# A change to a kernel

A Trainium2 kernel in raw Bass. Each change is traced through the code before it is run; then its result is given, and at the end why.

## The kernel

This version passes the check below. Parts that the changes do not touch are left out, as marked.

~~~python
from contextlib import ExitStack
import concourse.bass as bass
from concourse import mybir
F32 = mybir.dt.float32
F32R = mybir.dt.float32r
ALU = mybir.AluOpType
ACT = mybir.ActivationFunctionType
P = 128
EPS = 1e-5
DMA = 16
PACK = {}
_at = 0
# ... lines 13 to 17 left out
def build(nc, x, packed, win, xproj, dtproj, wout, w1, w2, ffn_b2, wg, wu, wd, out):
    B, L, DM = x.shape
    NE, _, FF = wg.shape
    NS = 16
    TOK = 512
    NCH = B * L // TOK
    NJ = TOK // P
    NB = TOK // L
    DI = win.shape[1] // 2
    NT = DI // P
# ... lines 28 to 38 stand in the diff
    DT0 = 2 * BC
    XP = DT0 + DTR
    x_view = x.rearrange("(c b) (h p) d -> c p (b h) d", b=NB, p=P)
    out_view = out.rearrange("(c b) (h p) d -> c p (b h) d", b=NB, p=P)
    with ExitStack() as ctx:
        def sb(name, shape, dt=F32):
            return ctx.enter_context(nc.sbuf_tensor(name, shape, dt))
        def ps(name, shape):
            return ctx.enter_context(nc.psum_tensor(name, shape, F32))
        def sem(name):
            return ctx.enter_context(nc.semaphore(name))
        par = sb("par", [P, PACKED])
        a_neg = sb("a_neg", [P, NT, NS])
        win_sb = sb("win_sb", [P, 2 * DI])
        xproj_sb = sb("xproj_sb", [P, NT, XP])
        dtproj_sb = sb("dtproj_sb", [XP, DI])
        wout_sb = sb("wout_sb", [P, NT, DM])
        w1_sb = sb("w1_sb", [P, FFT * P])
        w2_sb = sb("w2_sb", [P, FFT, DM])
        b2_rows = sb("b2_rows", [P, DM])
        wg_hi = sb("wg_hi", [P, NE, FF], F32R)
        wg_lo = sb("wg_lo", [P, NE, FF], F32R)
# ... lines 61 to 74 stand in the diff
        bcdt = sb("bcdt", [XP, TOK])
# ... lines 76 to 81 stand in the diff
        dA = sb("dA", [P, DA_RING, NT, NB, L])
# ... lines 83 to 101 stand in the diff
        ve = sb("ve", [P, 4, NJ])
        rstd = sb("rstd", [P, 4, NJ])
        ps_g = ps("ps_g", [P, GU_RING, TOK])
        ps_u = ps("ps_u", [P, GU_RING, TOK])
        ps_y = ps("ps_y", [P, TOK])
        ps_b = ps("ps_b", [P, TOK])
        ps_c = ps("ps_c", [P, TOK])
        ps_m = ps("ps_m", [P, TOK])
# ... lines 110 to 117 stand in the diff
        ln_var = [sem(f"ln_var{k}") for k in range(4)]
        ln_rstd = [sem(f"ln_rstd{k}") for k in range(4)]
        ln_done = [sem(f"ln_done{k}") for k in range(4)]
        aggr_held = sem("aggr_held")
        m_full, m_free = sem("m_full"), sem("m_free")
        xi_ready = sem("xi_ready")
        conv_taps = sem("conv_taps")
        xc_ready = sem("xc_ready")
        sp_abs = sem("sp_abs")
        sp_exps = sem("sp_exps")
        sp_logs = sem("sp_logs")
# ... lines 129 to 135 stand in the diff
        y_begun = sem("y_begun")
        y2_ready = sem("y2_ready")
        x1_ready = sem("x1_ready")
        x_hi_ready = sem("x_hi_ready")
        gu_full, silu_ready, hm_ready, down_done = (
            sem("gu_full"), sem("silu_ready"), sem("hm_ready"), sem("down_done"))
        yT_ready = sem("yT_ready")
        def wait(eng, s, value):
            if not (isinstance(value, int) and value <= 0):
# ... lines 145 to 155 stand in the diff
            before = sum(has(j, off) for j in range(-1, i) for _, _, off in M_USES)
            names = [n for _, n, off in M_USES if has(i, off)]
            return before + names.index(name) + 1
        ITER = list(range(-1, NCH + 2))
        def pipeline(eng, body):
            for i in ITER:
                if i < LOOP0 or i >= LOOP1:
                    body(i)
                elif i == LOOP0:
# ... lines 165 to 170 stand in the diff
            sp.dma_start(xf[:, :, :], x_view[0, :, :, :]).then_inc(xf_loaded, DMA)
            sp.dma_start(par[:, :], packed).then_inc(par_loaded, DMA)
            sp.dma_start(win_sb[:, :], win).then_inc(small_loaded, DMA)
            sp.dma_start(xproj_sb[:, :, :], xproj.rearrange("(k p) n -> p k n", p=P)).then_inc(small_loaded, DMA)
            sp.dma_start(dtproj_sb[DT0:XP, :], dtproj).then_inc(small_loaded, DMA)
            sp.dma_start(wout_sb[:, :, :], wout.rearrange("(k p) n -> p k n", p=P)).then_inc(small_loaded, DMA)
# ... lines 177 to 202 stand in the diff
            sp.wait_ge(stored, DMA * NCH)
        @block.tensor
        def _(pe):
            mm = nc.tensor.matmul
            def m_begin(i, name):
                wait(pe, m_free, m_count(i, name) - 1)
            def turn(dst, src):
# ... lines 210 to 224 stand in the diff
                r = k % GU_RING
                g = c * UNITS + k
                if k == 0:
                    wait(pe, m_free, m_count(c + 1, "turn3"))
                if isinstance(c, int) and c == 0 and f == 0 and e % 2 == 0:
                    pe.wait_ge(stage_lo, N_STAGE)
                wait(pe, hm_ready, g - GU_RING + 1)
                for bank, hi, lo in ((ps_g, wg_hi, wg_lo), (ps_u, wu_hi, wu_lo)):
                    cols = slice(f * P, (f + 1) * P)
                    mm(bank[:, r, :], hi[:, e, cols], x_hi[:, :], start=True, stop=False)
                    mm(bank[:, r, :], hi[:, e, cols], x_lo[:, :], start=False, stop=False)
                    last = mm(bank[:, r, :], lo[:, e, cols], x_hi[:, :], start=False, stop=True)
                last.then_inc(gu_full, 1)
            def down(c, k):
                e, f = divmod(k, FT)
                if k == 0:
                    wait(pe, yT_ready, c)
                    if isinstance(c, int) and c == 0:
                        pe.wait_ge(wd_loaded, DMA)
                    mm(ps_y[:, :], ident_r[:, :], x_hi[:, :], start=True, stop=False)
                    mm(ps_y[:, :], ident_r[:, :], x_lo[:, :], start=False, stop=False)
                wait(pe, hm_ready, c * UNITS + k + 1)
                mm(ps_y[:, :], wd_sb[:, e, f, :], hm[:, k % HM_RING, :], start=False,
                   stop=(k == UNITS - 1)).then_inc(down_done, 1)
            def misc(i, name):
                m_begin(i, name)
                if name in ("z0", "z1"):
                    t = int(name[1])
                    mm(ps_m[:, :], win_sb[:, DI + t * P:DI + (t + 1) * P], xnT[:, :],
                       start=True, stop=True).then_inc(m_full, 1)
                elif name in ("xi0", "xi1"):
                    if name == "xi0":
                        wait(pe, m_free, m_count(i, "turn1"))
                    t = int(name[2])
                    mm(ps_m[:, :], win_sb[:, t * P:(t + 1) * P], xnT[:, :],
                       start=True, stop=True).then_inc(m_full, 1)
                elif name == "turn1":
                    wait(pe, ln_done[0], i + 2)
                    turn(ps_m, xn1[:, :, :].rearrange("p j d -> p (j d)")).then_inc(m_full, 1)
                elif name == "x_proj":
                    wait(pe, xc_ready, 2 * (i + 2))
                    for t in range(NT):
                        last = mm(ps_m[0:XP, :], xproj_sb[:, t, :], xc[:, t, :], start=(t == 0), stop=(t == NT - 1))
                    last.then_inc(m_full, 1)
                elif name in ("dt0", "dt1"):
                    t = int(name[2])
                    wait(pe, m_free, m_count(i, "x_proj"))
                    mm(ps_m[:, :], dtproj_sb[DT0:XP, t * P:(t + 1) * P], bcdt[DT0:XP, :],
                       start=True, stop=True).then_inc(m_full, 1)
                elif name == "out_proj":
                    wait(pe, y2_ready, i)
                    for j in range(NJ):
                        for t in range(NT):
                            last = mm(ps_m[:, j * P:(j + 1) * P], y2[:, t, j * P:(j + 1) * P], wout_sb[:, t, :],
                                      start=(t == 0), stop=(t == NT - 1))
                    last.then_inc(m_full, 1)
                elif name in ("turn2", "turn3"):
                    k = int(name[4]) - 1
                    wait(pe, ln_done[k], i)
                    turn(ps_m, xn2[:, :, :].rearrange("p j d -> p (j d)")).then_inc(m_full, 1)
                elif name.startswith("ffn1_"):
                    t = int(name[5])
                    wait(pe, m_free, m_count(i, "turn2"))
                    mm(ps_m[:, :], w1_sb[:, t * P:(t + 1) * P], hT[:, :], start=True, stop=True).then_inc(m_full, 1)
                elif name == "ffn2":
                    wait(pe, m_free, m_count(i, "ffn1_3"))
                    for j in range(NJ):
                        for t in range(FFT):
                            last = mm(ps_m[:, j * P:(j + 1) * P], fh[:, t, j * P:(j + 1) * P], w2_sb[:, t, :],
                                      start=(t == 0), stop=(t == FFT - 1))
# ... lines 295 to 316 stand in the diff
        @block.scalar
        def _(act):
            fn = nc.scalar.activation
            def m_wait(i, name):
                act.wait_ge(m_full, m_count(i, name))
            def exps(c, n):
                g = c * NS + n
                wait(act, scanned, g - DA_RING + 1)
                for t in range(NT):
                    last = fn(dA[:, n % DA_RING, t, :, 1:L],
                              dt[:, t, :].rearrange("p (b l) -> p b l", b=NB)[:, :, 1:L],
                              ACT.Exp, scale=a_neg[:, t, n:n + 1])
                last.then_inc(dA_ready, 1)
            def burst(i, q):
                c, n0 = (i, (q + 1) * BURST) if q < 3 else (i + 1, 0)
                if q == 3:
# ... lines 333 to 341 stand in the diff
                g = c * UNITS + k
                act.wait_ge(gu_full, g + 1)
                wait(act, hm_ready, g - SG_RING + 1)
                fn(sg[:, k % SG_RING, :], ps_g[:, k % GU_RING, :], ACT.Silu).then_inc(silu_ready, 1)
            def copy_b(c, n):
                g = c * NS + n
                act.wait_ge(b_spread, g + 1)
                wait(act, w_ready, g - 1)
                fn(b_rep[:, n % 2, :], ps_b[:, :], ACT.Copy).then_inc(b_copied, 1)
            def begin_y(i):
                wait(act, y2_ready, i)
                for t in range(NT):
                    fn(y[:, t, :], xc[:, t, :], ACT.Copy, scale=col("D", t)).then_inc(y_begun, 1)
            def misc(i, name):
                m_wait(i, name)
                if name in ("z0", "z1"):
                    t = int(name[1])
                    wait(act, y2_ready, i)
                    fn(sz[:, t, :], ps_m[:, :], ACT.Silu).then_inc(m_free, 1)
                elif name == "turn1":
                    fn(xnT[:, :], ps_m[:, :], ACT.Identity, scale=col("g1"), bias=col("b1")).then_inc(m_free, 1)
                elif name in ("xi0", "xi1"):
                    t = int(name[2])
                    wait(act, sp_rest, 2 * (i + 1))
                    wait(act, u_ready, i + 1)
                    v = ps_m[:, :].rearrange("p (b l) -> p b l", b=NB)
                    fn(xi[:, t, :, TAPS - 1:], v, ACT.Copy).then_inc(xi_ready, 1)
                    fn(xc[:, t, :].rearrange("p (b l) -> p b l", b=NB), v, ACT.Copy,
                       scale=col("conv_w", TAPS * t + TAPS - 1)).then_inc(m_free, 1)
                elif name == "x_proj":
                    wait(act, bc_lo, i + 1)
                    fn(bcdt[:, :], ps_m[0:XP, :], ACT.Copy).then_inc(m_free, 1)
                elif name in ("dt0", "dt1"):
                    t = int(name[2])
                    if t == 0:
                        wait(act, dt_ready, i + 1)
                        if has(i, -1):
                            wait(act, m_full, m_count(i, "ffn2"))
                    fn(sp_exp[:, t, :], ps_m[:, :], ACT.Abs, bias=col("dt_b", t)).then_inc(sp_abs, 1)
                    fn(sp_relu[:, t, :], ps_m[:, :], ACT.Relu, bias=col("dt_b", t)).then_inc(m_free, 1)
                elif name == "turn2":
                    fn(hT[:, :], ps_m[:, :], ACT.Identity, scale=col("g2"), bias=col("b2")).then_inc(m_free, 1)
                elif name.startswith("ffn1_"):
                    t = int(name[5])
                    if t == 0 and has(i, 0):
                        wait(act, dt_ready, i + 1)
                    fn(fh[:, t, :], ps_m[:, :], ACT.Relu, bias=col("ffn_b1", t)).then_inc(m_free, 1)
# ... lines 389 to 439 stand in the diff
            def ln_stats(k, c, src):
                for j in range(NJ):
                    last = nc.vector.bn_stats(stats[:, k, j, :], src[:, j * P:(j + 1) * P])
                last.then_inc(ln_steps[k], 1)
                dve.wait_ge(ln_steps[k], 2 * c + 1)
                dve.sem_inc(aggr_held, 1)
                for j in range(NJ):
                    last = nc.vector.bn_aggr(mv[:, k, j, :], stats[:, k, j, :])
                last.then_inc(ln_steps[k], 1)
                dve.wait_ge(ln_steps[k], 2 * c + 2)
                ts(ve[:, k, :], mv[:, k, :, 1], EPS, None, ALU.add).then_inc(ln_var[k], 1)
            def ln_norm(k, c, dst, src):
                dve.wait_ge(ln_rstd[k], c + 1)
                for j in range(NJ):
# ... lines 454 to 459 stand in the diff
                g = i * NS + n
                dve.wait_ge(dA_ready, g + 1)
                dve.wait_ge(w_ready, g + 1)
                wait(dve, y_added, g)
# ... lines 464 to 469 stand in the diff
                dve.wait_ge(read_out, g + 1)
                if n == 0:
                    dve.wait_ge(y_begun, 2 * (i + 1))
                tt(y[:, :, :], y[:, :, :], h[:, :, :], ALU.add).then_inc(y_added, 1)
# ... lines 474 to 480 stand in the diff
                tt(flat(x1), flat(xb), ps_m[:, :], ALU.add).then_inc(m_free, 1)
                dve.wait_ge(m_free, m_count(i, "out_proj"))
                ln_stats(1, i - 1, flat(x1))
            def residual2(i):
                tt(flat(x1), flat(x1), flat(xb), ALU.add).then_inc(x1_ready, 1)
                dve.wait_ge(x1_ready, 3 * (i - 1) + 1)
                tt(x1[:, :, :], x1[:, :, :], b2_rows[:, :].unsqueeze(1).to_broadcast([P, NJ, DM]), ALU.add).then_inc(x1_ready, 2)
            def residual3(i):
                dve.wait_ge(x1_ready, 3 * i)
                dve.wait_ge(m_full, m_count(i, "ffn2"))
                tt(flat(x1), flat(x1), ps_m[:, :], ALU.add).then_inc(m_free, 1)
                dve.wait_ge(m_free, m_count(i, "ffn2"))
                ln_stats(2, i - 1, flat(x1))
            def conv(i, t):
                dve.wait_ge(m_free, m_count(i, f"xi{t}"))
                acc = xc[:, t, :].rearrange("p (b l) -> p b l", b=NB)
                for k in range(TAPS - 1):
                    if k:
                        dve.wait_ge(conv_taps, (TAPS - 1) * (2 * (i + 1) + t) + k)
                    stt(acc, xi[:, t, :, k:k + L], col("conv_w", TAPS * t + k), acc,
                        ALU.mult, ALU.add).then_inc(conv_taps, 1)
            def times(c, k):
                g = c * UNITS + k
                dve.wait_ge(silu_ready, g + 1)
                wait(dve, down_done, g - HM_RING + 1)
# ... lines 506 to 512 stand in the diff
            def body(i):
# ... lines 514 to 560 stand in the diff
            ts(a_neg[:, :, :], a_neg[:, :, :], -1.0, None, ALU.mult).then_inc(a_made, 1)
            pipeline(dve, body)
        @block.gpsimd
        def _(pool):
            tt = nc.gpsimd.tensor_tensor
            def rsqrt(k, c):
                pool.wait_ge(ln_var[k], c + 1)
                tt(rstd[:, k, :], ve[:, k, :], minus_half[:, :], ALU.pow).then_inc(ln_rstd[k], 1)
            def dbx(c, n):
                g = c * NS + n
                pool.wait_ge(b_copied, g + 1)
                wait(pool, scanned, g - W_RING + 1)
                if n == 0:
# ... lines 574 to 629 stand in the diff
           L0_ffn_Wg, L0_ffn_Wu, L0_ffn_Wd):
    import numpy as np
    import concourse.bacc as bacc
    from concourse.bass_utils import run_bass_kernel_spmd
    def channels(a, tail=1):
        a = np.asarray(a).reshape(-1, P, tail)
# ... lines 636 to 645 left out
    arrays = {
# ... lines 647 to 655 left out
        "wg": np.asarray(L0_ffn_Wg), "wu": np.asarray(L0_ffn_Wu), "wd": np.asarray(L0_ffn_Wd),
# ... lines 657 to 665 left out
~~~

## The check

Each version is built for the chip and then run in the instruction-level simulator with its race detector on. The run must end, and the outputs must be finite and agree with the reference within bounds. A version can fail by a data race, a semaphore race, a deadlock, NaN or inf, wrong values, a read of memory that it has not written, or a refusal by the build. The simulator fills memory that was never written with NaN and refuses most reads of bytes that still belong to an earlier tile. The race detector takes semaphore waits and drains, with what follows from them, as order. Queue order serves between TensorE's matmuls and transposes, except in the row-tile case below; on another engine it does not order a compute instruction's write after an earlier compute instruction's read, whatever the distance. It also counts as data races, when nothing orders them, two engines on one PSUM bank and 32-partition quadrant, reads included; two matmuls from different row tiles of one tiling mode into one bank and quadrant; and two Pool instructions in which different Q7 cores both read or both write the same 16 partitions, the cores being counted from each operand's start partition. A wait on an engine's compute instruction covers its earlier compute instructions. Most reads of SBUF or PSUM bytes last written under another tensor's name are refused, padding included.

## Change 1, to the kernel above

~~~diff
--- before.py
+++ after.py
@@ -28,11 +28,12 @@
     TAPS = 4
     FT = FF // P
     UNITS = NE * FT
-    HALF = UNITS // 2
     FFT = w1.shape[1] // P
     SLOTS = UNITS
-    DA_RING, W_RING, GU_RING, SG_RING, HM_RING = 8, 2, 2, 2, 4
+    SWITCH = 20
+    DA_RING, W_RING, GU_RING, SG_RING, HM_RING = 8, 2, 2, 2, 8
     BURST = 4
+    BURST_AT = (4, 12, 20, 28)
     assert SLOTS == 2 * NS and DM == P and DA_RING == 2 * BURST
     BC = 2 * NS
     DTR = dtproj.shape[0]
@@ -61,14 +62,16 @@
         wu_hi = sb("wu_hi", [P, NE, FF], F32R)
         wu_lo = sb("wu_lo", [P, NE, FF], F32R)
         wd_sb = sb("wd_sb", [P, NE, FT, DM])
-        w_stage = sb("w_stage", [P, 2, FF])
         ident = sb("ident", [P, P])
         ident_r = sb("ident_r", [P, P], F32R)
         pick = sb("pick", [2 * BC, BC])
         pick_r = sb("pick_r", [2 * BC, BC], F32R)
         minus_half = sb("minus_half", [P, NJ])
+        one = sb("one", [P, 1])
         xf = sb("xf", [P, NJ, DM])
-        xn1 = sb("xn1", [P, NJ, DM])
+        xn1_hT = sb("xn1_hT", [P, TOK])
+        xn1 = xn1_hT[:, :].rearrange("p (j d) -> p j d", d=DM)
+        hT = xn1_hT
         xnT = sb("xnT", [P, TOK])
         xi = sb("xi", [P, NT, NB, L + TAPS - 1])
         xc = sb("xc", [P, NT, TOK])
@@ -76,6 +79,7 @@
         sp_relu = sb("sp_relu", [P, NT, TOK])
         sz = sb("sz", [P, NT, TOK])
         bc = sb("bc", [2 * BC, TOK], F32R)
+        bc_late = sb("bc_late", [2 * BC, TOK], F32R)
         dt = sb("dt", [P, NT, TOK])
         u = sb("u", [P, NT, TOK])
         b_rep = sb("b_rep", [P, 2, TOK])
@@ -83,19 +87,19 @@
         w = sb("w", [P, W_RING, NT, TOK])
         h = sb("h", [P, NT, TOK])
         y = sb("y", [P, NT, TOK])
-        y2 = sb("y2", [P, NT, TOK])
         xb = sb("xb", [P, NJ, DM])
         x1 = sb("x1", [P, NJ, DM])
         xn2 = sb("xn2", [P, NJ, DM])
-        hT = sb("hT", [P, TOK])
         fh = sb("fh", [P, FFT, TOK])
         sp_exp = fh[:, 0:NT, :]
         sp_log = fh[:, NT:2 * NT, :]
+        y2 = fh[:, 0:NT, :]
         x_hi = sb("x_hi", [P, TOK], F32R)
         x_lo = sb("x_lo", [P, TOK], F32R)
         sg = sb("sg", [P, SG_RING, TOK])
         hm = sb("hm", [P, HM_RING, TOK])
-        yT = sb("yT", [P, TOK])
+        yT = xn2[:, :, :].rearrange("p j d -> p (j d)")
+        w_stage = hm[:, :, :].rearrange("p (r e) f -> p r e f", e=2)
         res = sb("res", [P, NJ, DM])
         stats = sb("stats", [P, 4, NJ, 6])
         mv = sb("mv", [P, 4, NJ, 2])
@@ -110,8 +114,9 @@
         def col(name, k=0):
             return par[:, PACK[name][0] + k:PACK[name][0] + k + 1]
         par_loaded, small_loaded, wd_loaded = sem("par_loaded"), sem("small_loaded"), sem("wd_loaded")
-        stage_loaded, stage_hi, stage_lo = sem("stage_loaded"), sem("stage_hi"), sem("stage_lo")
-        ident_steps, consts_made, a_exp, a_made = sem("ident_steps"), sem("consts_made"), sem("a_exp"), sem("a_made")
+        stage_loaded = [sem(f"stage_loaded{r}") for r in range(HM_RING // 2)]
+        stage_hi, stage_lo = sem("stage_hi"), sem("stage_lo")
+        ident_steps, consts_made, halves_made, a_exp, a_made = sem("ident_steps"), sem("consts_made"), sem("halves_made"), sem("a_exp"), sem("a_made")
         ring_zeroed, pads_zeroed = sem("ring_zeroed"), sem("pads_zeroed")
         xf_loaded, xb_loaded, stored = sem("xf_loaded"), sem("xb_loaded"), sem("stored")
         ln_steps = [sem(f"ln_steps{k}") for k in range(4)]
@@ -129,7 +134,7 @@
         sp_rest = sem("sp_rest")
         sp_round = sem("sp_round")
         dt_ready, u_ready = sem("dt_ready"), sem("u_ready")
-        bc_hi, bc_lo = sem("bc_hi"), sem("bc_lo")
+        bc_hi, bc_lo, bc_kept = sem("bc_hi"), sem("bc_lo"), sem("bc_kept")
         b_spread, c_spread, b_copied = sem("b_spread"), sem("c_spread"), sem("b_copied")
         dA_ready, w_ready = sem("dA_ready"), sem("w_ready")
         scanned, read_out, y_added = sem("scanned"), sem("read_out"), sem("y_added")
@@ -145,11 +150,11 @@
                 eng.wait_ge(s, value)
         def has(i, off):
             return not isinstance(i, int) or 0 <= i + off < NCH
-        M_USES = [(0, "z0", 0), (1, "z1", 0), (2, "out_proj", -1), (3, "turn1", 1), (4, "xi0", 1),
-                  (5, "turn2", -1), (6, "ffn1_0", -1), (7, "ffn1_1", -1), (8, "ffn1_2", -1),
-                  (9, "ffn1_3", -1), (10, "xi1", 1), (11, "ffn2", -1), (13, "x_proj", 1),
-                  (14, "turn3", -1), (16, "dt0", 1), (17, "dt1", 1), (20, "turn4", -2)]
-        LOOP0, LOOP1 = 2, NCH - 1
+        M_USES = [(0, "z0", 0), (1, "z1", 0), (2, "turn1", 1), (3, "out_proj", -1), (4, "xi0", 1),
+                  (7, "xi1", 1), (8, "turn2", -1), (9, "ffn1_0", -1), (10, "ffn1_1", -1), (11, "ffn1_2", -1),
+                  (12, "ffn1_3", -1), (15, "ffn2", -1), (16, "x_proj", 1), (17, "dt0", 1), (18, "dt1", 1),
+                  (19, "turn3", -1), (24, "turn4", -2)]
+        LOOP0, LOOP1 = 2, NCH - 2
         def m_count(i, name):
             if not isinstance(i, int):
                 return m_count(LOOP0, name) + (i - LOOP0) * len(M_USES)
@@ -165,6 +170,15 @@
                     with eng.Fori(LOOP0, LOOP1) as r:
                         body(r)
         N_STAGE = 2 * NE // 2
+        STAGE_RING = HM_RING // 2
+        def stage_piece(i, k):
+            at = {(0, 3 * p + 1): p for p in range(N_STAGE)}
+            return at.get((i, k)) if isinstance(i, int) else None
+        def unit_at(k):
+            return (-2, UNITS - SWITCH + k) if k < SWITCH else (-1, k - SWITCH)
+        def down_slot(j):
+            burst = min(b for b in BURST_AT + (BURST_AT[0] + SLOTS,) if b > j)
+            return burst + 2 if burst - j <= 3 else burst if burst - j <= 5 else j + 6
         block = ctx.enter_context(nc.Block())
         @block.sync
         def _(sp):
@@ -177,26 +191,32 @@
             sp.dma_start(w1_sb[:, :], w1).then_inc(small_loaded, DMA)
             sp.dma_start(w2_sb[:, :, :], w2.rearrange("(k p) n -> p k n", p=P)).then_inc(small_loaded, DMA)
             sp.dma_start(b2_rows[:, :], ffn_b2).then_inc(small_loaded, DMA)
-            for s in range(N_STAGE):
+            def load_piece(s):
                 src = (wg, wu)[s // (NE // 2)]
                 e = 2 * (s % (NE // 2))
-                wait(sp, stage_lo, s)
-                sp.dma_start(w_stage[:, :, :], src[e:e + 2, :, :].rearrange("e p f -> p e f")).then_inc(stage_loaded, DMA)
-                if s == 1:
-                    sp.dma_start(wd_sb[:, :, :, :], wd.rearrange("e (k p) d -> p e k d", p=P)).then_inc(wd_loaded, DMA)
+                wait(sp, stage_lo, s - STAGE_RING + 1)
+                sp.dma_start(w_stage[:, s % STAGE_RING, :, :], src[e:e + 2, :, :].rearrange("e p f -> p e f")).then_inc(stage_loaded[s % STAGE_RING], DMA)
+            for s in range(STAGE_RING):
+                load_piece(s)
+            sp.wait_ge(ln_done[0], 1)
+            sp.dma_start(xf[:, :, :], x_view[1, :, :, :]).then_inc(xf_loaded, DMA)
+            sp.dma_start(wd_sb[:, :, :, :], wd.rearrange("e (k p) d -> p e k d", p=P)).then_inc(wd_loaded, DMA)
             def body(i):
-                if has(i, 2):
-                    wait(sp, ln_done[0], i + 2)
-                    sp.dma_start(xf[:, :, :], x_view[bass.ds(i + 2, 1), :, :, :].rearrange("c p j d -> p (c j) d")).then_inc(xf_loaded, DMA)
                 if has(i, -1):
                     wait(sp, x1_ready, 3 * (i - 1))
                     sp.dma_start(xb[:, :, :], x_view[bass.ds(i - 1, 1), :, :, :].rearrange("c p j d -> p (c j) d")).then_inc(xb_loaded, DMA)
                 if has(i, -2):
                     sp.wait_ge(m_free, m_count(i, "turn4"))
                     sp.dma_start(out_view[bass.ds(i - 2, 1), :, :, :].rearrange("c p j d -> p (c j) d"), res[:, :, :]).then_inc(stored, DMA)
+                if has(i, 3):
+                    wait(sp, ln_done[0], i + 3)
+                    sp.dma_start(xf[:, :, :], x_view[bass.ds(i + 3, 1), :, :, :].rearrange("c p j d -> p (c j) d")).then_inc(xf_loaded, DMA)
             for i in ITER:
                 if i < LOOP0 or i >= LOOP1 - 1:
                     body(i)
+                    if i == -1:
+                        for s in range(STAGE_RING, N_STAGE):
+                            load_piece(s)
                 elif i == LOOP0:
                     with sp.Fori(LOOP0, LOOP1 - 1) as r:
                         body(r)
@@ -210,15 +230,17 @@
                 for j in range(NJ):
                     last = nc.tensor.transpose(dst[:, j * P:(j + 1) * P], src[:, j * P:(j + 1) * P], ident[:, :])
                 return last
-            def spread(c, n):
-                g = c * NS + n
+            def spread_b(c, n):
                 if n == 0:
                     wait(pe, bc_lo, c + 1)
-                wait(pe, b_copied, g)
+                wait(pe, b_copied, c * NS + n)
                 mm(ps_b[:, :], pick_r[:, n:n + 1].to_broadcast([2 * BC, P]), bc[:, :],
                    start=True, stop=True).then_inc(b_spread, 1)
-                wait(pe, read_out, g)
-                mm(ps_c[:, :], pick_r[:, NS + n:NS + n + 1].to_broadcast([2 * BC, P]), bc[:, :],
+            def spread_c(c, n):
+                if n == 0:
+                    wait(pe, bc_kept, c + 1)
+                wait(pe, read_out, c * NS + n)
+                mm(ps_c[:, :], pick_r[:, NS + n:NS + n + 1].to_broadcast([2 * BC, P]), bc_late[:, :],
                    start=True, stop=True).then_inc(c_spread, 1)
             def up(c, k):
                 e, f = divmod(k, FT)
@@ -295,22 +317,26 @@
                     last.then_inc(m_full, 1)
                 elif name == "turn4":
                     wait(pe, yT_ready, i - 1)
-                    turn(ps_m, yT[:, :]).then_inc(m_full, 1)
+                    turn(ps_m, yT).then_inc(m_full, 1)
             def body(i):
                 for k in range(SLOTS):
-                    uo, uk = (-2, HALF + k) if k < HALF else (-1, k - HALF)
-                    if has(i, uo):
-                        up(i + uo, uk)
-                    if k % 2 == 1 and k < SLOTS - 1 and has(i, 0):
-                        spread(i, (k + 1) // 2)
-                    if k == SLOTS - 1 and has(i, 1):
-                        spread(i + 1, 0)
+                    if k % 2 == 0:
+                        c, n = (0, k // 2 + 1) if k < SLOTS - 2 else (1, 0)
+                        if has(i, c):
+                            spread_b(i + c, n)
+                    elif has(i, 0):
+                        spread_c(i, k // 2)
+                    for j in range(k - SLOTS, k):
+                        if j + SLOTS > 0 and (down_slot(j) if j >= 0 else down_slot(j + SLOTS) - SLOTS) == k:
+                            off, unit = unit_at(j) if j >= 0 else (-2, j + SLOTS - SWITCH)
+                            if has(i, off):
+                                down(i + off, unit)
+                    off, unit = unit_at(k)
+                    if has(i, off):
+                        up(i + off, unit)
                     for slot, name, off in M_USES:
                         if slot == k and has(i, off):
                             misc(i, name)
-                    do, dk = (-2, HALF + k - 2) if k < HALF + 2 else (-1, k - HALF - 2)
-                    if has(i, do):
-                        down(i + do, dk)
             pe.wait_ge(consts_made, 3)
             pe.wait_ge(small_loaded, 7 * DMA)
             pipeline(pe, body)
@@ -333,9 +359,10 @@
                     wait(act, dt_ready, i + 2)
                 for n in range(n0, n0 + BURST):
                     exps(c, n)
-            def softplus_logs(i):
+            def softplus_exp(i):
                 act.wait_ge(sp_abs, 2 * (i + 2))
                 fn(sp_exp, sp_exp, ACT.Exp, scale=-1.0).then_inc(sp_exps, 1)
+            def softplus_log(i):
                 act.wait_ge(sp_exps, i + 2)
                 fn(sp_log, sp_exp, ACT.Ln, bias=1.0).then_inc(sp_logs, 1)
             def silu(c, k):
@@ -389,51 +416,50 @@
                 elif name == "turn3":
                     wait(act, gu_full, UNITS * (i - 1))
                     fn(x_hi[:, :], ps_m[:, :], ACT.Copy).then_inc(x_hi_ready, 1)
+            def split_hi(s):
+                dst = (wg_hi, wu_hi)[s // (NE // 2)]
+                e = 2 * (s % (NE // 2))
+                act.wait_ge(stage_loaded[s % STAGE_RING], DMA * (s // STAGE_RING + 1))
+                fn(dst[:, e:e + 2, :], w_stage[:, s % STAGE_RING, :, :], ACT.Copy).then_inc(stage_hi, 1)
             def conv_silu(i, t):
                 act.wait_ge(conv_taps, (TAPS - 1) * (2 * (i + 1) + t + 1))
                 fn(xc[:, t, :], xc[:, t, :], ACT.Silu, bias=col("conv_b", t)).then_inc(xc_ready, 1)
             def body(i):
                 for k in range(SLOTS):
+                    if k % 2 == 0:
+                        c, n = (0, k // 2 + 1) if k < SLOTS - 2 else (1, 0)
+                        if has(i, c):
+                            copy_b(i + c, n)
                     if k == 1 and has(i, 0):
                         begin_y(i)
-                    q, at = divmod(k, 8)
-                    if at == 3 and has(i, 0 if q < 3 else 1):
-                        burst(i, q)
-                    if k == 19 and has(i, 1):
-                        softplus_logs(i)
-                    if k == HALF + 2 and has(i, -2):
+                    if k in BURST_AT:
+                        q = BURST_AT.index(k)
+                        if has(i, 0 if q < 3 else 1):
+                            burst(i, q)
+                        if q == 2 and has(i, 1):
+                            softplus_exp(i)
+                    if k == 23 and has(i, -2):
                         act.wait_ge(down_done, UNITS * (i - 1))
-                        fn(yT[:, :], ps_y[:, :], ACT.Copy).then_inc(yT_ready, 1)
-                    uo, uk = (-2, HALF + k) if k < HALF else (-1, k - HALF)
-                    if has(i, uo):
-                        silu(i + uo, uk)
-                    if k % 2 == 1 and k < SLOTS - 1 and has(i, 0):
-                        copy_b(i, (k + 1) // 2)
-                    if k == SLOTS - 1 and has(i, 1):
-                        copy_b(i + 1, 0)
+                        fn(yT, ps_y[:, :], ACT.Copy).then_inc(yT_ready, 1)
+                    off, unit = unit_at(k)
+                    if has(i, off):
+                        silu(i + off, unit)
                     for slot, name, off in M_USES:
                         if slot == k and has(i, off) and name not in ("out_proj", "ffn2", "turn4"):
                             misc(i, name)
-                    if k in (5, 12) and has(i, 1):
-                        conv_silu(i, 0 if k == 5 else 1)
+                    if k in (9, 11) and has(i, 1):
+                        conv_silu(i, 0 if k == 9 else 1)
+                    if k == 24 and has(i, 1):
+                        softplus_log(i)
+                    if stage_piece(i, k) is not None:
+                        split_hi(stage_piece(i, k))
             act.wait_ge(par_loaded, DMA)
             lo, hi = PACK["A_log"]
             fn(a_neg[:, :, :].rearrange("p t n -> p (t n)"), par[:, lo:hi], ACT.Exp).then_inc(a_exp, 1)
             act.wait_ge(a_made, 1)
             act.wait_ge(ring_zeroed, 1)
             act.wait_ge(pads_zeroed, 1)
-            body(-1)
-            for s in range(N_STAGE):
-                dst = (wg_hi, wu_hi)[s // (NE // 2)]
-                e = 2 * (s % (NE // 2))
-                act.wait_ge(stage_loaded, DMA * (s + 1))
-                fn(dst[:, e:e + 2, :], w_stage[:, :, :], ACT.Copy).then_inc(stage_hi, 1)
-            for i in ITER[1:]:
-                if i < LOOP0 or i >= LOOP1:
-                    body(i)
-                elif i == LOOP0:
-                    with act.Fori(LOOP0, LOOP1) as r:
-                        body(r)
+            pipeline(act, body)
         @block.vector
         def _(dve):
             tt, ts, stt = nc.vector.tensor_tensor, nc.vector.tensor_scalar, nc.vector.scalar_tensor_tensor
@@ -454,6 +480,8 @@
                     last = ts(dst[:, j, :], src[:, j * P:(j + 1) * P], mv[:, k, j, 0:1], rstd[:, k, j:j + 1],
                               ALU.subtract, ALU.mult)
                 return last
+            def norm1(c):
+                ln_norm(0, c, xn1, flat(xf)).then_inc(ln_done[0], 1)
             def flat(tile):
                 return tile[:, :, :].rearrange("p j d -> p (j d)")
             def scan(i, n):
@@ -464,6 +492,8 @@
                 nc.vector.tensor_tensor_scan(
                     flat(h), dA[:, n % DA_RING, :, :, :].rearrange("p t b l -> p (t b l)"),
                     w[:, n % W_RING, :, :].rearrange("p t l -> p (t l)"), 0.0, ALU.mult, ALU.add).then_inc(scanned, 1)
+            def read(i, n):
+                g = i * NS + n
                 dve.wait_ge(scanned, g + 1)
                 dve.wait_ge(c_spread, g + 1)
                 tt(h[:, :, :], h[:, :, :], ps_c[:, :].unsqueeze(1).to_broadcast([P, NT, TOK]), ALU.mult).then_inc(read_out, 1)
@@ -474,7 +504,9 @@
             def gate(i):
                 dve.wait_ge(y_added, NS * i)
                 dve.wait_ge(m_free, m_count(i - 1, "z1"))
-                tt(y2[:, :, :], y[:, :, :], sz[:, :, :], ALU.mult).then_inc(y2_ready, 1)
+                if has(i, 0):
+                    dve.wait_ge(dt_ready, i + 1)
+                tt(y2, y[:, :, :], sz[:, :, :], ALU.mult).then_inc(y2_ready, 1)
             def residual1(i):
                 dve.wait_ge(xb_loaded, DMA * i)
                 dve.wait_ge(m_full, m_count(i, "out_proj"))
@@ -506,7 +538,8 @@
                 tt(hm[:, k % HM_RING, :], sg[:, k % SG_RING, :], ps_u[:, k % GU_RING, :], ALU.mult).then_inc(hm_ready, 1)
             def split_bc(i):
                 dve.wait_ge(m_free, m_count(i, "x_proj"))
-                wait(dve, c_spread, NS * (i + 1))
+                wait(dve, b_spread, NS * (i + 1))
+                wait(dve, bc_kept, i + 1)
                 nc.vector.tensor_copy(bc[:, :], bcdt[0:2 * BC, :]).then_inc(bc_hi, 1)
                 dve.wait_ge(bc_hi, i + 2)
                 tt(bc[BC:2 * BC, :], bcdt[BC:2 * BC, :], bc[BC:2 * BC, :].bitcast(F32), ALU.subtract).then_inc(bc_lo, 1)
@@ -514,47 +547,51 @@
                 for k in range(SLOTS):
                     if k == 0 and has(i, -1):
                         gate(i)
-                    if k == 1 and has(i, 1):
-                        dve.wait_ge(xf_loaded, DMA * (i + 2))
-                        ln_stats(0, i + 1, flat(xf))
-                    if k == 2 and has(i, 1):
-                        if has(i, 0):
-                            dve.wait_ge(m_full, m_count(i - 1, "turn1"))
-                        ln_norm(0, i + 1, xn1, flat(xf)).then_inc(ln_done[0], 1)
+                    off, unit = unit_at(k)
+                    if has(i, off):
+                        times(i + off, unit)
+                    if k == 19 and has(i, -1):
+                        dve.wait_ge(x_hi_ready, i)
+                        tt(x_lo[:, :], ps_m[:, :], x_hi[:, :].bitcast(F32), ALU.subtract).then_inc(m_free, 1)
+                    if has(i, 0):
+                        (scan if k % 2 == 0 else read)(i, k // 2)
                     if k == 3 and has(i, -1):
                         residual1(i)
-                    if k == 4 and has(i, -1):
+                    if k == 6 and has(i, -1):
                         ln_norm(1, i - 1, xn2, flat(x1)).then_inc(ln_done[1], 1)
-                    if k == 5 and has(i, 1):
+                    if k == 7 and has(i, 1):
                         conv(i, 0)
-                    if k == 7 and has(i, -1):
-                        residual2(i)
-                    if k == 11 and has(i, 1):
+                    if k == 9 and has(i, 1):
                         conv(i, 1)
                     if k == 12 and has(i, -1):
+                        residual2(i)
+                    if k == 15 and has(i, -1):
                         residual3(i)
-                    if k == 13 and has(i, -1):
+                    if k == 17 and has(i, -1):
                         ln_norm(2, i - 1, xn2, flat(x1)).then_inc(ln_done[2], 1)
-                    if k == 15 and has(i, -1):
-                        dve.wait_ge(x_hi_ready, i)
-                        tt(x_lo[:, :], ps_m[:, :], x_hi[:, :].bitcast(F32), ALU.subtract).then_inc(m_free, 1)
-                    if k == 20 and has(i, 1):
+                    if k == 22 and has(i, 1):
                         dve.wait_ge(sp_exps, i + 2)
                         ts(xi[:, :, :, TAPS - 1:], sp_exp.rearrange("p t (b l) -> p t b l", b=NB), 1.0, -1.0,
                            ALU.add, ALU.add).then_inc(sp_round, 1)
-                    if k == 22 and has(i, -2):
+                    if k == 24 and has(i, -2):
                         dve.wait_ge(m_full, m_count(i, "turn4"))
                         ln_stats(3, i - 2, ps_m[:, :])
-                    if k == 23 and has(i, -2):
+                    if k == 26 and has(i, -2):
                         wait(dve, stored, DMA * (i - 2))
                         ln_norm(3, i - 2, res, ps_m[:, :]).then_inc(m_free, 1)
-                    if k == SLOTS - 2 and has(i, 1):
+                    if k == 26 and has(i, 2):
+                        dve.wait_ge(xf_loaded, DMA * (i + 3))
+                        ln_stats(0, i + 2, flat(xf))
+                    if k == 28 and has(i, 1):
                         split_bc(i)
-                    if k % 2 == 0 and has(i, 0):
-                        scan(i, k // 2)
-                    uo, uk = (-2, HALF + k) if k < HALF else (-1, k - HALF)
-                    if has(i, uo):
-                        times(i + uo, uk)
+                    if k == 30 and has(i, 2):
+                        dve.wait_ge(m_full, m_count(i, "turn1"))
+                        if has(i, -1):
+                            dve.wait_ge(m_full, m_count(i, "ffn1_3"))
+                        norm1(i + 2)
+            dve.wait_ge(xf_loaded, DMA)
+            ln_stats(0, 0, flat(xf))
+            norm1(0)
             nc.vector.memset(dA[:, :, :, :, 0:1], 0.0).then_inc(ring_zeroed, 1)
             nc.vector.memset(xi[:, :, :, 0:TAPS - 1], 0.0).then_inc(pads_zeroed, 1)
             dve.wait_ge(a_exp, 1)
@@ -574,56 +611,68 @@
                     pool.wait_ge(u_ready, c + 1)
                 tt(w[:, n % W_RING, :, :], u[:, :, :], b_rep[:, n % 2, :].unsqueeze(1).to_broadcast([P, NT, TOK]),
                    ALU.mult).then_inc(w_ready, 1)
-            def softplus_sum(i):
+            def softplus_sum(i, part):
                 e = sp_exp.rearrange("p t (b l) -> p t b l", b=NB)
-                pool.wait_ge(sp_round, i + 2)
-                pool.wait_ge(sp_logs, i + 2)
-                tt(e, e, xi[:, :, :, TAPS - 1:], ALU.subtract).then_inc(sp_rest, 1)
-                pool.wait_ge(sp_rest, 2 * (i + 1) + 1)
-                tt(sp_log, sp_log, sp_exp, ALU.add).then_inc(sp_rest, 1)
-                pool.wait_ge(sp_rest, 2 * (i + 2))
-                pool.wait_ge(m_free, m_count(i, "dt1"))
-                wait(pool, dA_ready, NS * (i + 1))
-                tt(dt[:, :, :], sp_relu[:, :, :], sp_log, ALU.add).then_inc(dt_ready, 1)
+                if part == 0:
+                    pool.wait_ge(sp_round, i + 2)
+                    pool.wait_ge(sp_logs, i + 2)
+                    tt(e, e, xi[:, :, :, TAPS - 1:], ALU.subtract).then_inc(sp_rest, 1)
+                elif part == 1:
+                    pool.wait_ge(sp_rest, 2 * (i + 1) + 1)
+                    tt(sp_log, sp_log, sp_exp, ALU.add).then_inc(sp_rest, 1)
+                else:
+                    pool.wait_ge(sp_rest, 2 * (i + 2))
+                    pool.wait_ge(m_free, m_count(i, "dt1"))
+                    wait(pool, dA_ready, NS * (i + 1))
+                    tt(dt[:, :, :], sp_relu[:, :, :], sp_log, ALU.add).then_inc(dt_ready, 1)
+            def scale_xc(i):
+                pool.wait_ge(dt_ready, i + 2)
+                wait(pool, w_ready, NS * (i + 1))
+                tt(u[:, :, :], dt[:, :, :], xc[:, :, :], ALU.mult).then_inc(u_ready, 1)
+            def keep_bc(i):
+                pool.wait_ge(bc_lo, i + 2)
+                wait(pool, c_spread, NS * (i + 1))
+                tt(bc_late[:, :], bc[:, :].bitcast(F32), one[0:2 * BC, :].to_broadcast([2 * BC, TOK]), ALU.mult).then_inc(bc_kept, 1)
+            def split_lo(s):
+                hi, lo = ((wg_hi, wg_lo), (wu_hi, wu_lo))[s // (NE // 2)]
+                e = 2 * (s % (NE // 2))
+                pool.wait_ge(stage_hi, s + 1)
+                tt(lo[:, e:e + 2, :], w_stage[:, s % STAGE_RING, :, :], hi[:, e:e + 2, :].bitcast(F32),
+                   ALU.subtract).then_inc(stage_lo, 1)
             def body(i):
                 for k in range(SLOTS):
-                    for ln, slot, off in ((0, 1, 1), (1, 3, -1), (2, 12, -1), (3, 22, -2)):
+                    if k % 2 == 0 and k < SLOTS - 2 and has(i, 0):
+                        dbx(i, k // 2 + 1)
+                    if k == SLOTS - 2 and has(i, 1):
+                        dbx(i + 1, 0)
+                    for ln, slot, off in ((1, 4, -1), (2, 16, -1), (3, 25, -2), (0, 28, 2)):
                         if k == slot and has(i, off):
                             rsqrt(ln, i + off)
-                    if k % 2 == 1 and k < SLOTS - 1 and has(i, 0):
-                        dbx(i, (k + 1) // 2)
-                    if k == 20 and has(i, 1):
-                        softplus_sum(i)
+                    if k in (24, 25, 26) and has(i, 1):
+                        softplus_sum(i, k - 24)
+                    if k == SLOTS - 3 and has(i, 1):
+                        scale_xc(i)
                     if k == SLOTS - 1 and has(i, 1):
-                        pool.wait_ge(dt_ready, i + 2)
-                        wait(pool, w_ready, NS * (i + 1))
-                        tt(u[:, :, :], dt[:, :, :], xc[:, :, :], ALU.mult).then_inc(u_ready, 1)
-                        dbx(i + 1, 0)
-            nc.gpsimd.memset(minus_half[:, :], -0.5).then_inc(ident_steps, 1)
+                        keep_bc(i)
+                    if stage_piece(i, k) is not None:
+                        split_lo(stage_piece(i, k))
+            nc.gpsimd.memset(minus_half[:, :], -0.5).then_inc(halves_made, 1)
+            nc.gpsimd.memset(one[:, :], 1.0).then_inc(halves_made, 1)
             nc.gpsimd.memset(ident[:, :], 0.0).then_inc(ident_steps, 1)
             nc.gpsimd.memset(pick[:, :], 0.0).then_inc(ident_steps, 1)
-            pool.wait_ge(ident_steps, 3)
+            pool.wait_ge(ident_steps, 2)
             nc.gpsimd.affine_select(out=ident[:, :], in_=ident[:, :], compare_op=ALU.not_equal, fill=1.0,
                                     base=0, pattern=[[-1, P]], channel_multiplier=1).then_inc(consts_made, 1)
             for part in range(2):
                 nc.gpsimd.affine_select(out=pick[:, :], in_=pick[:, :], compare_op=ALU.not_equal, fill=1.0,
                                         base=-part * BC, pattern=[[-1, BC]], channel_multiplier=1).then_inc(ident_steps, 1)
-                pool.wait_ge(ident_steps, 4 + part)
+                pool.wait_ge(ident_steps, 3 + part)
             pool.wait_ge(consts_made, 1)
+            pool.wait_ge(halves_made, 2)
+            rsqrt(0, 0)
             nc.gpsimd.tensor_copy(ident_r[:, :], ident[:, :]).then_inc(consts_made, 1)
             nc.gpsimd.tensor_copy(pick_r[:, :], pick[:, :]).then_inc(consts_made, 1)
-            body(-1)
-            for s in range(N_STAGE):
-                hi, lo = ((wg_hi, wg_lo), (wu_hi, wu_lo))[s // (NE // 2)]
-                e = 2 * (s % (NE // 2))
-                pool.wait_ge(stage_hi, s + 1)
-                tt(lo[:, e:e + 2, :], w_stage[:, :, :], hi[:, e:e + 2, :].bitcast(F32), ALU.subtract).then_inc(stage_lo, 1)
-            for i in ITER[1:]:
-                if i < LOOP0 or i >= LOOP1:
-                    body(i)
-                elif i == LOOP0:
-                    with pool.Fori(LOOP0, LOOP1) as r:
-                        body(r)
+            pipeline(pool, body)
 def kernel(L0_attn_x, L0_attn_in_proj_w, L0_attn_conv_w, L0_attn_conv_b, L0_attn_x_proj_w, L0_attn_dt_proj_w,
            L0_attn_dt_proj_b, L0_attn_A_log, L0_attn_D, L0_attn_out_proj_w, L0_attn_ln1_g, L0_attn_ln1_b,
            L0_attn_ln2_g, L0_attn_ln2_b, L0_attn_ffn_w1, L0_attn_ffn_b1, L0_attn_ffn_w2, L0_attn_ffn_b2,
~~~

### Trace

1. The diff, in order.
- Constants: `HALF` goes, `SWITCH = 20`, `HM_RING` 4 to 8, `BURST_AT = (4, 12, 20, 28)`.
- Storage: `xn1` and `hT` share `xn1_hT`; `y2` becomes `fh[:, 0:NT]`; `yT` a view of `xn2`; `w_stage` a view of `hm`; `bc_late` and `one` are new.
- Semaphores: `stage_loaded` becomes four; `halves_made`, `bc_kept` are new.
- `M_USES` is reordered, `LOOP1 = NCH - 2`; `stage_piece`, `unit_at`, `down_slot` are new.
- SP: staging ring of 4; `xf` is loaded an iteration earlier.
- PE: `spread` splits in two, downs follow `down_slot`. ACT, DVE, Pool: new slots, staging inside body 0, `norm1` two chunks ahead, scan and read split, `keep_bc`.

2. Space per partition: `w_stage` (2*FF*4, 4 KiB if FF is 512), `hT` 2, `y2` 4 and `yT` 2 KiB go; `hm` gains 8 KiB, `bc_late` 2 KiB. The total does not grow. `w_stage` needs FF equal to TOK; the line fixing FF is not printed, so the shape is taken as fitting: FT = 4, NE = 8, `N_STAGE` = 8, UNITS = 32.

3. Does the down order stay monotone and fit `hm`? `down_slot`: 0→4, 1-3→6, 4→10, 5→11, 6-8→12, 9-11→14, 12→18, 13→19, 14-16→20, 17-19→22, 20→26, 21→27, 22-24→28, 25-27→30, 28→34, 29→35, 30 and 31→36, which is slot 4 of the next body, where j = -2, -1, 0 come in that order. The lag is at most 6. `times` waits `down_done, g - HM_RING + 1`, so unit j+8 needs unit j, already issued by slot j+6. Last unit of chunk i-2 is j = 19, at slot 22; ACT copies `yT` at 23; unit 0 of chunk i-1 goes down at slot 26 on `yT_ready` = i-1. No cycle.

4. Do the staging views clash with `times`? Pieces 0-3 load into unwritten `hm`. Piece 4 waits `stage_lo` ≥ 1, so both readers of its slot are done, since `split_lo` itself waits `stage_hi`. `split_hi(p)` runs at i = 0, slot 3p+1, up to 22. SP issues pieces 4-7 after body(-1), which only needs `ln_done[0]` ≥ 2 from slot 30 of body -1. The first `up(0, 0)` is at i = 1, k = 20, with integer c = 0 and waits `stage_lo` 8; `times(0, 0)` follows through `gu_full` and `silu_ready`. The tensor name remains `hm`.

5. `y2` over `sp_exp` and `fh`. `gate(i)` waits `dt_ready, i + 1`, hence Pool, ACT and DVE uses of chunk i's softplus are over; `dt0` had waited `m_full` of `ffn2`, so PE's `fh` reads are over too. At i = NCH that wait is skipped; `residual3(NCH-1)` on DVE waited `ffn2`, and no softplus came in body NCH-1. `ffn1_0` writes `fh[:, 0]` after a wait on PE's `m_full`, which covers the earlier `out_proj` reading `y2`. Closed on both ends.

6. `xn1_hT`. `norm1(i+2)` at slot 30 waits `m_full` of `turn1` and of `ffn1_3`. ACT's `turn2` writes `hT` after `m_full` of turn2 (slot 8), behind turn1 (slot 2) on PE. At i = -1 there is no `ffn1_3` and the guard omits it. Prologue: `norm1(0)` needs Pool's `rsqrt(0, 0)`, which waits `halves_made` 2 and `ln_var`; DVE raises `ln_var` without needing Pool.

7. `yT` over `xn2`. Up to i = NCH, ACT's k = 23 copy follows its own `m_wait` for turn3, PE's last read of `xn2`; at i = NCH+1, which has no turn3, its wait on `down_done` covers the earlier turn4. `turn4` then reads; the next DVE write of `xn2` (k = 6) follows k = 24's wait on `m_full` of turn4. Is DVE's own x1 write-after-read safe between `ln_norm(1)` at 6 and `residual2` at 12? `read` at k = 7 waits `read_out` of its own later instruction, covering it; at i = NCH, `silu_ready` for slots 9-12 follows ACT's turn2 instead.

8. `bc` and `bc_late`. `split_bc(i)` waits `b_spread` NS*(i+1) (last at PE slot 28) and `bc_kept` i+1. `keep_bc(i)` waits `bc_lo` i+2 and `c_spread` NS*(i+1) (PE slot 31). `spread_c(i+1, 0)` waits `bc_kept` i+2. At i = -1 the low waits vanish and `bc_kept` becomes 1 for chunk 0. PE slot 30's `spread_b` needs DVE slot 28, which needs PE slot 28 only. `bc_late` is wholly written, 2*BC partitions, before PE reads; the Pool multiply touches SBUF only.

9. Scan supply. Bursts at 4, 12, 20 make n = 4-7, 8-11, 12-15 for scans at slots 8, 16, 24; slot 28 makes the next 0-3 after `dt_ready`. `exps` n = 12..15 need scans 4-7 (slot 14). Slot 28 needs Pool part 2 at 26, which needs ACT logs at 24 and `dA_ready` from 20. `dbx(i+1, 0)` at 30 needs `u_ready` from 29 and scan 14 at 28. All look backward.

10. The m bank. PE, ACT and DVE follow list order; each PE entry waits for the previous free. `turn3` (19) is freed by `x_lo` at DVE 19, before `up` at 20; `turn4` by DVE 26. In the loop every `has` holds for i from 2 to NCH-3, so 17 per trip is right. `gate`'s `m_count(i - 1, "z1")` at i = 2 in the loop comes out one low, as body 1 has 16 uses; does that expose `sz`? DVE had already waited later `m_free` values in body 1, such as `out_proj`. Closed.

11. SP order: xb early, store after slot 26, `xf` for chunk i+3 after norm1(i+2) at slot 30; `ln_stats(0, i+2)` at 26 needs the load issued in body i-1. SP's own loop ends at NCH-4, where i+3 = NCH-1 is in range.

12. Begin_y reads `xc` before ACT's `xi0` rewrites it: PE's xi0 waits `m_free` of turn1, behind `begin_y` on ACT. Constants: `ident_steps` 2, then 3 and 4, `consts_made` 3 still agree.

13. No step leaves an open fault. The riskiest new access is `gate` writing `y2` into `fh`, closed by `dve.wait_ge(dt_ready, i + 1)`. The forecast is a pass; residual doubt lies in the unprinted shapes and the density of the reschedule.

Verdict before the run: it passes the check (chance of passing: 77 in 100).

### Result

The version passed the check.

## Why change 1 passed

A near version deadlocked:

~~~text
DeadlockException: Deadlock detected!
simulate(): machine quiescent with 6 timeline(s) still parked — deadlock:
  Core 0: SP waits for DVE, DVE waits for SP.
  The program has branches, so an instruction said to be still to come may never run.
  Core 0: SP is stuck at I-81 (DMACopy, kernel.py:207): ln_done0 (Sem131) is 3 and must be >= 4. DVE I-4435 (TensorScalarPtr, kernel.py:480) would add 1, but comes 141 instructions after I-4204, where DVE is stuck; 1 more instruction would add to it.
[cut]
~~~

From that version to this one:

~~~diff
--- before.py
+++ after.py
@@ -203,7 +203,4 @@
             sp.dma_start(wd_sb[:, :, :, :], wd.rearrange("e (k p) d -> p e k d", p=P)).then_inc(wd_loaded, DMA)
             def body(i):
-                if has(i, 3):
-                    wait(sp, ln_done[0], i + 3)
-                    sp.dma_start(xf[:, :, :], x_view[bass.ds(i + 3, 1), :, :, :].rearrange("c p j d -> p (c j) d")).then_inc(xf_loaded, DMA)
                 if has(i, -1):
                     wait(sp, x1_ready, 3 * (i - 1))
@@ -212,4 +209,7 @@
                     sp.wait_ge(m_free, m_count(i, "turn4"))
                     sp.dma_start(out_view[bass.ds(i - 2, 1), :, :, :].rearrange("c p j d -> p (c j) d"), res[:, :, :]).then_inc(stored, DMA)
+                if has(i, 3):
+                    wait(sp, ln_done[0], i + 3)
+                    sp.dma_start(xf[:, :, :], x_view[bass.ds(i + 3, 1), :, :, :].rearrange("c p j d -> p (c j) d")).then_inc(xf_loaded, DMA)
             for i in ITER:
                 if i < LOOP0 or i >= LOOP1 - 1:
~~~

The easiest break was the order of SP's waits. `wait(sp, ln_done[0], i + 3)` is met only by `norm1(i + 2)`, which DVE issues at slot 30 of the same body. DVE cannot get there before `residual1(i)` at slot 3, which waits `xb_loaded, DMA * i`, a load that SP issues in body i.

The near version put the `xf` wait first. Its message fits i = 1: `ln_done0` is 3, from `norm1(0)`, `norm1(1)` and `norm1(2)`, and must be 4, while the raising TensorScalarPtr lies 141 instructions past the point where DVE is stuck. That point, I-4204, is likely the `xb_loaded` wait; the cut message does not name it.

In the passing version the `xb` load leads. Its wait, `x1_ready, 3 * (i - 1)`, is met by `residual2` of body i-1. The store's wait needs DVE slot 26, and only then comes the wait on slot 30. `ln_stats(0, i + 2)` at slot 26 uses a load issued one body earlier.

The kernel before the change also had its `xf` wait ahead of `xb`, but its norm stood at `k == 2`, ahead of `residual1` at `k == 3`.

The deciding rule comes from the code: SP issues in order, so a wait also holds back every later DMA. Neither version was run on a chip.

The trace in hindsight. The forecast was right. Step 11 came closest: it lists `xb` early, the store after slot 26 and `xf` after slot 30, which is the safe order. It does not follow `xb_loaded` to `residual1` at slot 3, so it never shows that the reverse order closes a cycle; step 13 ranks `gate` writing `y2` as the riskiest access instead.

The recount agrees on the `down_slot` table, 16 uses of the m bank in body 1 against 17 in the loop, and SP's last loop trip at NCH-4.

Step 2 took FF equal to TOK, and so NE = 8 and FT = 4, from lines not printed; the passing build and run settle that doubt for the check.

To carry over. When a change moves a producer later in another engine's body, list the waits on the in-order DMA queue by the slot that meets each, and check that no wait stands ahead of a load which the same body needs at an earlier slot.
